# A change to a kernel

A Trainium2 kernel in raw Bass. Each change is traced through the code before it is run; then its result is given, and at the end why.

## The inputs

From the reference program:

~~~python
kernel_name = 'mk_seq_postln_d2_jaxref_r8_41e072'
~~~

The reference program's inputs, by name, type and shape:

~~~text
L0_attn_hidden_states: float32 [8, 256, 512]
L0_attn_q_a_w: float32 [512, 192]
L0_attn_q_a_norm_w: float32 [192]
L0_attn_q_b_w: float32 [192, 6144]
L0_attn_kv_a_w: float32 [512, 128]
L0_attn_kv_a_norm_w: float32 [64]
L0_attn_kv_b_w: float32 [64, 8192]
L0_attn_o_w: float32 [4096, 512]
L0_attn_idx_wq_w: float32 [512, 2048]
L0_attn_idx_wk_w: float32 [512, 128]
L0_attn_idx_weights_w: float32 [512, 16]
L0_ffn_gate_qweight: int32 [64, 1376]
L0_ffn_gate_scales: float16 [4, 1376]
L0_ffn_gate_zeros: int32 [4, 172]
L0_ffn_up_qweight: int32 [64, 1376]
L0_ffn_up_scales: float16 [4, 1376]
L0_ffn_up_zeros: int32 [4, 172]
L0_ffn_down_qweight: int32 [172, 512]
L0_ffn_down_scales: float16 [11, 512]
L0_ffn_down_zeros: int32 [11, 64]
L1_attn_Wq: float32 [512, 512]
L1_attn_Wk: float32 [128, 512]
L1_attn_Wv: float32 [128, 512]
L1_attn_Wo: float32 [512, 512]
L1_attn_bo: float32 [512]
L1_ffn_W: float32 [512, 512]
L1_ffn_lora_A: float32 [32, 512]
L1_ffn_lora_B: float32 [512, 32]
L1_ffn_magnitude: float32 [512]
~~~

## The kernel

This version passes the check below. Parts that the changes do not touch are left out, as marked.

~~~python
from contextlib import ExitStack
import numpy as np
import concourse.bass as bass
from concourse import mybir
F32 = mybir.dt.float32
F16 = mybir.dt.float16
BF16 = mybir.dt.bfloat16
I32 = mybir.dt.int32
U16 = mybir.dt.uint16
F32R = mybir.dt.float32r
ALU = mybir.AluOpType
ACT = mybir.ActivationFunctionType
AX = mybir.AxisListType
P = 128
B, S, D = 8, 256, 512
TOK = B * S
NT = TOK // P
# ... lines 18 to 53 left out
def build_in(nc, ctx, a, out):
    pe, act, dve, pool, sync = nc.tensor, nc.scalar, nc.vector, nc.gpsimd, nc.sync
    sems = {}
    def sem(name):
        if name not in sems:
            sems[name] = ctx.enter_context(nc.semaphore(name))
        return sems[name]
# ... lines 61 to 140 left out
    ffn = ExitStack()
    sq = packed[:, 0:KT * D].rearrange("p (k n) -> p k n", k=KT)
    la = sb(ffn, "la", [R, D])
    lb = sb(ffn, "lb", [R, D])
    ones = sb(ffn, "ones", [P, P])
    d16 = [sb(ffn, f"d16{i}", [P, 512], F16) for i in range(3)]
    wtmp = sb(ffn, "wtmp", [P, D])
    cdiag = wtmp[:].rearrange("p (k n) -> p k n", k=KT)
    colnorm = sb(ffn, "colnorm", [P, D])
    nib = sb(ffn, "nib", [P, 512], U16)
    ints = sb(ffn, "ints", [P, 2, FM, KT, P], F32R)
    mag = sb(ffn, "mag", [P, KT])
    ccol = sb(ffn, "ccol", [P, KT])
    gs16 = sb(ffn, "gs16", [P, 2, FM, KT], F16)
    gs = sb(ffn, "gs", [P, 2, FM, KT])
    Wdh = sb(ffn, "Wdh", [P, FM, D], F32R)
    Wdl = sb(ffn, "Wdl", [P, FM, D], F32R)
    x1h = sb(ffn, "x1h", [P, KT, QUARTER], F32R)
    x1l = sb(ffn, "x1l", [P, KT, QUARTER], F32R)
    gate = [sb(ffn, f"gate{i}", [P, QUARTER]) for i in range(2)]
    up = [sb(ffn, f"up{i}", [P, QUARTER]) for i in range(2)]
    half = [sb(ffn, f"half{i}", [P, QUARTER]) for i in range(2)]
    inter = sb(ffn, "inter", [P, QUARTER])
    HELD = 3
    inth = [sb(ffn, f"inth{i}", [P, QUARTER], F32R) for i in range(HELD)]
    intl = [sb(ffn, f"intl{i}", [P, QUARTER], F32R) for i in range(HELD)]
    y16 = [sb(ffn, f"y16{i}", [P, D], F16) for i in range(4)]
    ffn.close()
# ... lines 169 to 202 left out
    Wfl = sb(gqa, "Wfl", [P, KT, D], F32R)
# ... lines 204 to 236 left out
    def tensor_index():
# ... lines 238 to 283 left out
        def folds(b, g):
# ... lines 285 to 288 left out
            elif g == 1:
                tensor_fold_q(0, 1, (sem("fold_q"), 1))
            elif g == 2:
# ... lines 292 to 427 left out
    def tensor_down(s, half):
# ... lines 429 to 434 left out
        for i in (2 * half, 2 * half + 1):
            cols = slice(i * P, (i + 1) * P)
            if m == 0 and q >= 1:
                pe.wait_ge(sem("y16"), 4 * (q - 1) + i + 1)
# ... lines 439 to 444 left out
            elif half == 1 and i == 3:
                ins.then_inc(sem("down_part"), 1)
    def tensor_ffn():
        def x1_transpose(t):
            if t >= 4 and t % 4 < 2:
                pe.wait_ge(sem("y_act"), 2 * (2 * FM * (t // 4) - 1) + t % 4 + 1)
            elif t >= 4:
# ... lines 452 to 455 left out
        def products(s, kind):
# ... lines 457 to 460 left out
            for k in range(KT):
                if m == 0 and kind == 0:
                    pe.wait_ge(sem("x1T"), 4 * q + 4)
                elif k < 2:
# ... lines 465 to 498 left out
        for q in range(4):
            for m in range(FM):
# ... lines 501 to 515 left out
                elif s == ADAPT + 6:
                    norm_total()
                elif s == ADAPT + 8:
                    norm_spread()
    def tensor_gqa():
# ... lines 521 to 560 left out
                pe.wait_ge(sem("y16"), NT - 3)
# ... lines 562 to 566 left out
        def sequence_work(b, step, starting=False):
            if step in (1, 5):
                x2_transpose(2 * b + (step == 5))
            if step == 6:
                qkv_k(b, PJ, starting)
            if step == 7:
                qkv_v(b, ALT[b] if starting else PJ, starting)
            if step in (8, 9, 14, 15):
                g = (8, 9, 14, 15).index(step)
                qkv_q(b, g, ALT[b] if starting and g % 2 else PJ, starting)
# ... lines 577 to 601 left out
            if t in (0, 2) and h == 0:
                pe.wait_ge(sem("kones"), b + 1)
            for blk in range(2):
                if i >= 1:
                    pe.wait_ge(sem("gexp"), 2 * (i - 1) + blk + 1)
                pe.matmul(PS[:, GT + blk, :], ks[b % 2][0:100, h // 2, h % 2, blk * P:(blk + 1) * P],
                          qs[b % 2][0:100, h // 2, :, j * P:(j + 1) * P], start=True, stop=True).then_inc(sem("gst"), 1)
        def g_attend(t, u, blk):
            b = t // 2
            if blk == 0:
                if t == NT - 1 and u == 1:
                    pe.wait_ge(sem("gexp"), 16 * NT)
                if t % 2 == 0 and u == 0:
                    pe.wait_ge(sem("v32"), b + 1)
            for c in range(4):
                m = pe.matmul(PS[32 * c:32 * c + 32, GY, :], v32[b % 3][:, blk, 4 * u + c, :],
                              gp[4 * u + c][:, blk, :], start=(blk == 0), stop=(blk == 1))
            if blk == 1:
                m.then_inc(sem("gpv"), 1)
        def g_normalise(t, u):
            pe.wait_ge(sem("yraw"), 2 * t + u + 1)
            misc_take()
            for g in range(G):
                m = pe.transpose(PS[:, TB2, g * P:(g + 1) * P], yraw[u][:, g * P:(g + 1) * P], ident[:])
            m.then_inc(sem("ytok_ps"), 1)
            misc_free[0] = (sem("ytok"), 2 * t + u + 1)
        def g_output(t, part):
            if part == 0:
                pe.wait_ge(sem("yT"), t + 1)
                if t == 0:
                    pe.wait_ge(sem("linear_lo"), 2 * KT)
                if t >= 1:
                    pe.wait_ge(sem("lin_added"), t)
            for k in range(2 * part, 2 * part + 2):
                pe.matmul(PS[:, OUT, :], yTh[:, k, :], woh[:, k, :], start=(k == 0), stop=False)
                pe.matmul(PS[:, OUT, :], yTh[:, k, :], wol[:, k, :], start=False, stop=False)
                m = pe.matmul(PS[:, OUT, :], yTl[:, k, :], woh[:, k, :], start=False, stop=(k == KT - 1))
            if part == 1:
                m.then_inc(sem("g_out"), 1)
        def linear2(t, part):
            if part == 0:
                pe.wait_ge(sem("x3T"), t + 1)
                pe.wait_ge(sem("gqa_added"), t + 1)
            for k in range(2 * part, 2 * part + 2):
                pe.matmul(PS[:, OUT, :], x3Th[:, k, :], Wfh[:, k, :], start=(k == 0), stop=False)
                pe.matmul(PS[:, OUT, :], x3Th[:, k, :], Wfl[:, k, :], start=False, stop=False)
                m = pe.matmul(PS[:, OUT, :], x3Tl[:, k, :], Wfh[:, k, :], start=False, stop=(k == KT - 1))
            if part == 1:
                m.then_inc(sem("lin"), 1)
        def tile_work(t, h):
            p = t - 1
            if h < 2:
                if h == 0 and p >= 1:
                    linear1(p - 1)
                if p >= 0:
                    g_attend(p, 1, h)
            if h == 2 and p >= 0:
                g_normalise(p, 1)
            if h in (2, 3) and p >= 1:
                linear2(p - 1, h - 2)
            if h == 3 and p >= 0:
                y_transpose(p)
            if h in (4, 5):
                if t < NT:
                    g_attend(t, 0, h - 4)
                if p >= 0:
                    g_output(p, h - 4)
            if h == 6 and t < NT:
                g_normalise(t, 0)
        x2_transpose(0)
        tensor_down(LAST - 1, 0)
        x2_transpose(1)
        tensor_down(LAST - 1, 1)
        for step in range(6, 10):
            sequence_work(0, step, starting=True)
        tensor_down(LAST, 0)
        tensor_down(LAST, 1)
        for step in range(10, 16):
            sequence_work(0, step, starting=True)
        for step in range(10):
# ... lines 682 to 689 stand in the diff
        pe.wait_ge(*bank1_free[1])
        pe.wait_ge(sem("y16"), NT)
        for i in range(8 * NT):
            t, h = divmod(i, 8)
            b, step = divmod(i, 16)
            transposed_scores(i)
            if i + AHEAD < 8 * NT:
                row_maxima(i + AHEAD)
            tile_work(t, h)
            if b + 2 < B:
                sequence_work(b + 2, step)
            if i + AHEAD < 8 * NT and (i + AHEAD) % 8 == 7:
                max_rows((i + AHEAD) // 8)
        for h in range(6):
            tile_work(NT, h)
        linear1(NT - 1)
        for part in range(2):
            linear2(NT - 1, part)
    def tensor_program():
        tensor_index()
        tensor_attention()
        tensor_ffn()
        tensor_gqa()
    def scalar_fold(c, name, k, hi, src):
        if c >= 2:
            act.wait_ge(sem("oproj"), (c - 1) * NT)
        act.activation(hi, src, ACT.Copy).then_inc(sem(name), 1)
    def scalar_fold_q(c, k):
        act.wait_ge(sem("fold_qk"), 2 * c + k + 1)
        scalar_fold(c, "fold_q_hi", k, heads((Wh0, Wh1)[k][c % 2][:])[:, :, 0:KVR], heads(PS[:, MISC, 0:256]))
    def scalar_fold_pe(c):
        act.wait_ge(sem("wt_q"), 48 * (c + 1))
        for k in range(2):
            scalar_fold(c, "fold_pe_hi", k, heads((Wh0, Wh1)[k][c % 2][:])[:, :, KVR:P], heads(wt_pe[:, k, :]))
    def scalar_fold_o(c, p):
        act.wait_ge(sem("fold_vo"), 2 * c + p + 1)
        scalar_fold(c, "fold_o_hi", p, Woh[c % 2][:, p, :], PS[:, MISC, :])
    def scalar_index():
        def queries(n):
            act.wait_ge(sem("idx_q"), n + 1)
            act.activation(iqT[n % 2][:], PS[:, 1 + n % 2, :], ACT.Copy).then_inc(sem("iqT"), 1)
        def relus(n):
            for u in (2 * n, 2 * n + 1):
                act.wait_ge(sem("idx_scores"), u + 1)
                if u >= 3:
                    act.wait_ge(sem("idx_acc"), 2 * u - 4)
                act.activation(rel[u % 3][:], PS[:, 3 + u % 4, :], ACT.Relu).then_inc(sem("relu"), 1)
        def squares(t):
            act.wait_ge(sem("a1"), t + 1)
            act.activation(junk[:, 0:QR], PS[:, LB, 0:QR], ACT.Square, scale=float(QR ** -0.5),
                           accum_out=ssq[:, 0:1]).then_inc(sem("ssq"), 1)
            act.wait_ge(sem("ssq"), 2 * t + 1)
            act.activation(junk[:, 0:KVR], PS[:, LB, QR:QR + KVR], ACT.Square, scale=float(KVR ** -0.5),
                           accum_out=ssq[:, 1:2]).then_inc(sem("ssq"), 1)
        def latents_T(t):
            act.wait_ge(sem("latT_ps"), t + 1)
            act.activation(qh0[:, t, :], PS[:, LB, 0:P], ACT.Copy)
            act.activation(q1s[0:HALF, t, :], PS[0:HALF, LB, 2 * P:3 * P], ACT.Copy)
            act.activation(kT[:, t, :], PS[:, LB, P:2 * P], ACT.Copy).then_inc(sem("kT"), 1)
        def folds(b, g):
            if b == B - 1 and g < 2:
                scalar_fold_q(0, g)
            elif b == B - 1:
                scalar_fold_o(0, g - 2)
        for b in range(B):
            if b:
                latents_T(2 * b - 1)
            queries(4 * b)
            queries(4 * b + 1)
            squares(2 * b)
            relus(4 * b)
            folds(b, 0)
            queries(4 * b + 2)
            latents_T(2 * b)
            relus(4 * b + 1)
            folds(b, 1)
            queries(4 * b + 3)
            squares(2 * b + 1)
            for g in (2, 3):
                relus(4 * b + g)
# ... lines 770 to 816 left out
    def scalar_ffn():
# ... lines 818 to 852 left out
        def y_half(t):
            act.wait_ge(sem("down"), t + 1)
            if t >= 4:
                act.wait_ge(sem("ffn_added"), t - 3)
            act.activation(y16[t % 4][:], PS[:, DB + t % 4, :], ACT.Copy).then_inc(sem("y16"), 1)
# ... lines 858 to 881 left out
                    weight_hi(m)
                if q and m == 1:
                    y_half(4 * q - 4)
                    y_half(4 * q - 3)
                if ADAPT < s <= ADAPT + KT:
                    lora_square(s - ADAPT - 1)
        return inter_hi, y_half
    def scalar_gqa(inter_hi, y_half):
        def transposed(name, t, dst):
            act.wait_ge(sem(name + "_ps"), t + 1)
            act.activation(dst, PS[:, TB2, :].rearrange("p (k n) -> p k n", k=KT), ACT.Copy).then_inc(sem(name), 1)
        def x2_transposed(t):
            transposed("x2T", t, x2T[:, :, (t % 2) * P:(t % 2 + 1) * P])
        def x3_transposed(t):
            if t >= 1:
                act.wait_ge(sem("lin"), t)
            act.wait_ge(sem("x3T_ps"), t + 1)
            act.activation(x3Th[:], PS[:, TB2, :].rearrange("p (k n) -> p k n", k=KT), ACT.Copy).then_inc(sem("x3Th"), 1)
        def y_transposed(t):
            if t >= 1:
                act.wait_ge(sem("g_out"), t)
            act.wait_ge(sem("yT_ps"), t + 1)
            act.activation(yTh[:], PS[:, TB2, :].rearrange("p (k n) -> p k n", k=KT), ACT.Copy).then_inc(sem("yTh"), 1)
        def weights_hi():
            act.wait_ge(sem("down"), NT)
            for k in range(KT):
                act.activation(Wfh[:, k, :], Wf[:, k, :], ACT.Copy).then_inc(sem("linear_hi"), 1)
            act.wait_ge(sem("wo"), 32)
            for k in range(KT):
                act.activation(woh[:, k, :], wo[k], ACT.Copy).then_inc(sem("linear_hi"), 1)
        def v_parts(b, bank):
            act.wait_ge(sem("v_ps"), b + 1)
            if b < 3:
                act.wait_ge(sem("v32_ones"), b + 1)
            act.activation(v32[b % 3][:, :, :, 0:HD],
                           PS[:, bank, 0:S].rearrange("p (b h d) -> p b h d", b=2, d=HD), ACT.Copy).then_inc(sem("v32"), 1)
        def q_parts(b, g, bank):
            act.wait_ge(sem("q_ps"), G * b + g + 1)
            if b >= 1 and g == 0:
                for p2 in range(KVH // 2):
                    act.wait_ge(sem(f"qs{p2}"), 48 * b)
            act.activation(qhi[:, g, :], PS[:, bank, 0:S], ACT.Copy, scale=float(HD ** -0.5)).then_inc(sem("qhi"), 1)
        def sequence_work(b, step, starting=False):
            if step in (1, 5):
                x2_transposed(2 * b + (step == 5))
            if step == 7:
                v_parts(b, ALT[b] if starting else PJ)
            if step in (8, 9, 14, 15):
                g = (8, 9, 14, 15).index(step)
                q_parts(b, g, ALT[b] if starting and g % 2 else PJ)
        def exps(i):
            t, h = divmod(i, 8)
            if t >= 1 and h % 4 == 0:
                act.wait_ge(sem("gpv"), 2 * (t - 1) + h // 4 + 1)
            if t == 0 and h < 2:
                act.wait_ge(sem("linear_lo"), KT + 2 * h + 2)
            for blk in range(2):
                act.wait_ge(sem("gst"), 2 * i + blk + 1)
                act.activation(gp[h][:, blk, :], PS[:, GT + blk, :], ACT.Exp).then_inc(sem("gexp"), 1)
        def evacuate(t, u):
            act.wait_ge(sem("gpv"), 2 * t + u + 1)
            if t == 0 and u == 0:
                act.wait_ge(sem("linear_lo"), KT)
            act.activation(yraw[u], PS[:, GY, :], ACT.Copy).then_inc(sem("yraw"), 1)
        def tile_work(t, h):
            p = t - 1
            if h == 0 and p >= 1:
                x3_transposed(p - 1)
            if h == 1 and p >= 0:
                evacuate(p, 1)
            if h == 3 and p >= 0:
                y_transposed(p)
            if h == 5 and t < NT:
                evacuate(t, 0)
        for step in range(6):
            sequence_work(0, step, starting=True)
        inter_hi(LAST)
        for step in range(6, 14):
            sequence_work(0, step, starting=True)
        for t in range(NT - 4, NT):
# ... lines 962 to 970 stand in the diff
            exps(i)
            tile_work(t, h)
            if b + 2 < B:
                sequence_work(b + 2, step)
        for h in range(6):
            tile_work(NT, h)
        x3_transposed(NT - 1)
    def scalar_program():
        scalar_index()
        scalar_attention()
        scalar_gqa(*scalar_ffn())
    settled = [0]
    def settle(ins):
        settled[0] += 1
        ins.then_inc(sem("vector_settled"), 1)
        dve.wait_ge(sem("vector_settled"), settled[0])
    def vector_fold(c, name, lo, hi, src):
        dve.tensor_tensor(lo, src, hi.bitcast(F32), ALU.subtract).then_inc(sem(name), 1)
    def vector_fold_q(c, k):
        dve.wait_ge(sem("fold_q_hi"), 2 * c + k + 1)
        lo, hi = (heads(W[k][c % 2][:])[:, :, 0:KVR] for W in ((Wl0, Wl1), (Wh0, Wh1)))
        vector_fold(c, "fold_q", lo, hi, heads(PS[:, MISC, 0:256]))
    def vector_fold_pe(c):
        for k in range(2):
            dve.wait_ge(sem("fold_pe_hi"), 2 * c + k + 1)
            lo, hi = (heads(W[k][c % 2][:])[:, :, KVR:P] for W in ((Wl0, Wl1), (Wh0, Wh1)))
            vector_fold(c, "fold_pe", lo, hi, heads(wt_pe[:, k, :]))
    def vector_fold_o(c, p):
        dve.wait_ge(sem("fold_o_hi"), 2 * c + p + 1)
        vector_fold(c, "fold_o", Wol[c % 2][:, p, :], Woh[c % 2][:, p, :], PS[:, MISC, :])
    def vector_topk(b, n):
        acc = accs[b % 2][:]
        if n == 0:
            dve.wait_ge(sem("idx_acc"), IH * (b + 1))
            dve.scalar_tensor_tensor(acc, acc, float(ID ** -0.5), causal1[:], ALU.mult,
                                     ALU.add).then_inc(sem("topk"), 1)
        elif n <= ROUNDS:
            dve.wait_ge(sem("topk"), (2 * ROUNDS + 1) * b + 2 * n - 1)
            dve.max(top8[:], acc).then_inc(sem("topk"), 1)
            dve.wait_ge(sem("topk"), (2 * ROUNDS + 1) * b + 2 * n)
            dve.match_replace(acc, top8[:], acc, TAKEN).then_inc(sem("topk"), 1)
        else:
            dve.wait_ge(sem("topk"), (2 * ROUNDS + 1) * (b + 1))
            dve.tensor_scalar(mask1[:, b, :], acc, (TAKEN + NOT_CAUSAL) / 2, MASKED,
                              ALU.is_gt, ALU.mult).then_inc(sem("mask1"), 1)
    def vector_layer_add(stage, t, bank, tag):
        dve.tensor_tensor(X[:, t, :], X[:, t, :], bank, ALU.add).then_inc(sem(tag + "_added"), 1)
    def vector_layer_norm(stage, t, bank, tag):
        vector_layer_add(stage, t, bank, tag)
        vector_layer_stats(stage, t, tag)
    def vector_layer_stats(stage, t, tag):
        n = norm_number(stage, t)
        k = n % 4
        x = X[:, t, :]
        if stage >= 2 and t >= 2:
            dve.wait_ge(sem(tag + "_normed"), t - 1)
        elif stage >= 2:
            dve.wait_ge(sem("ffn_normed"), NT - 3 + n % 4)
        elif t >= 4:
            dve.wait_ge(sem(tag + "_normed"), t - 3)
        elif stage == 1:
            dve.wait_ge(sem("attn_normed"), NT - 3 + t)
        dve.wait_ge(sem(tag + "_added"), t + 1)
        settle(dve.bn_stats(stat[:, k, :], x))
        settle(dve.bn_aggr(mv[:, k, :], stat[:, k, :]))
        dve.tensor_scalar(stat[:, k, 0:1], mv[:, k, 1:2], EPS, None, ALU.add).then_inc(sem("ln_var"), 1)
    def vector_index():
        dve.memset(minus_half[:], -0.5).then_inc(sem("minus_half"), 1)
        def keys(b):
            dve.wait_ge(sem("idx_keys"), b + 1)
            dve.tensor_copy(ikT[b % 2][:], PS[:, 0, 0:S])
            dve.tensor_scalar(iw[b % 2][:], PS[:, 0, S:S + IH], float(IH ** -0.5), None,
                              ALU.mult).then_inc(sem("iw"), 1)
        def weigh(b, g):
            for u in (8 * b + 2 * g, 8 * b + 2 * g + 1):
                dve.wait_ge(sem("relu"), u + 1)
                for h in range(2):
                    head = 2 * (u % 8) + h
                    acc, w = accs[b % 2][:], iw[b % 2][:, head:head + 1]
                    r = rel[u % 3][:, h * S:(h + 1) * S]
# ... lines 1051 to 1087 left out
        def folds(b, g):
            if b == B - 1 and g < 2:
                vector_fold_q(0, g)
            elif b == B - 1:
# ... lines 1092 to 1198 left out
    def vector_ffn():
# ... lines 1200 to 1256 left out
        def norm_add(t):
            dve.wait_ge(sem("y16"), t + 1)
            vector_layer_add(1, t, y16[t % 4][:], "ffn")
# ... lines 1260 to 1269 left out
        for q in range(4):
            for m in range(FM):
# ... lines 1272 to 1300 left out
                elif q and 2 <= m <= 9:
                    vector_layer_stats(1, 4 * q - 5 + m // 2, "ffn")
                if ADAPT <= s < ADAPT + KT:
                    lora_product(s - ADAPT)
                elif s == ADAPT + 6:
                    norm_root()
                elif s == ADAPT + 7:
                    norm_spread()
                elif s == ADAPT + 8:
                    norm_take()
                elif ADAPT + 9 < s <= ADAPT + 9 + KT:
# ... lines 1312 to 1315 left out
    def vector_gqa(norm_add):
        def spare_rows(i):
            dve.tensor_copy(ks[i][96:100], kones_f[96:100].unsqueeze(1)
                            .broadcast_to([4, KVH // 2, 2, S])).then_inc(sem("kones"), 1)
# ... lines 1320 to 1327 left out
            dve.wait_ge(sem("klr"), b + 1)
            for p in range(2):
                dve.tensor_scalar(khi[:, p, :], khr[:].bitcast(F32), hpar[:, p:p + 1], None, ALU.mult)
                dve.tensor_scalar(klo[:, p, :], klr[:], hpar[:, p:p + 1], None, ALU.mult).then_inc(sem("klo"), 1)
        def q_parts(b, g, bank):
            dve.wait_ge(sem("qhi"), G * b + g + 1)
            if b >= 1 and g == 0:
                for p2 in range(KVH // 2):
                    dve.wait_ge(sem(f"qs{p2}"), 48 * b)
            dve.scalar_tensor_tensor(qlo[:, g, :], bank[:, 0:S], float(HD ** -0.5), qhi[:, g, :].bitcast(F32),
                                     ALU.mult, ALU.subtract).then_inc(sem("qlo"), 1)
        def sequence_work(b, step, starting=False):
            if step == 6:
                k_parts(b, PS[:, PJ, :])
            if step in (8, 9, 14, 15):
                g = (8, 9, 14, 15).index(step)
                q_parts(b, g, PS[:, ALT[b] if starting and g % 2 else PJ, :])
        def row_maxima(i):
            t, r = divmod(i, 8)
            p2, g0 = r // 2, 2 * (r % 2)
            if t >= 2 and r == 0:
                dve.wait_ge(sem("mT"), t - 1)
            for g in (g0, g0 + 1):
                a_ = g % 2
                dve.wait_ge(sem("gs"), 2 * i + a_ + 1)
                dve.tensor_reduce(gmax[t % 2][:, :, p2, g], PS[:, GS + a_, :].rearrange("p (h n) -> p h n", h=2),
                                  AX.X, ALU.max, negate=True).then_inc(sem("gmax"), 1)
        def max_rows(t):
            dve.wait_ge(sem("mT_ps"), t + 1)
            dve.tensor_copy(mT[:], PS[0:KVH * G, TB2, 0:P]).then_inc(sem("mT"), 1)
            if t >= 2:
                dve.wait_ge(sem(f"mrow{t % 2}"), 32 * (t // 2))
            dve.wait_ge(sem("mT"), t + 1)
            settle(dve.tensor_copy(mhi[t % 2][:], mT[:]))
            dve.tensor_tensor(mlo[t % 2][:], mT[:], mhi[t % 2][:].bitcast(F32), ALU.subtract).then_inc(sem("mlo"), 1)
        def divide(t, u):
            y = PS[:, TB2, :].rearrange("p (g h d) -> p g h d", g=G, d=32)
            dve.wait_ge(sem("ytok_ps"), 2 * t + u + 1)
            settle(dve.reciprocal(grs[:].unsqueeze(3), y[:, :, :, HD:HD + 1]))
            dst = ytok[t % 2][:, u * 256:(u + 1) * 256].rearrange("p (h g d) -> p g h d", g=G, d=HD)
            for g in range(G):
                m = dve.tensor_tensor(dst[:, g], y[:, g, :, 0:HD],
                                      grs[:, g].unsqueeze(2).broadcast_to([P, 4, HD]), ALU.mult)
            m.then_inc(sem("ytok"), 1)
        def normalise(stage, t, tag):
            n = norm_number(stage, t)
            dve.wait_ge(sem("ln_rstd"), n + 1)
            dve.tensor_scalar(X[:, t, :], X[:, t, :], mv[:, n % 4, 0:1], rstd[:, n % 4, :], ALU.subtract,
                              ALU.mult).then_inc(sem(tag + "_normed"), 1)
        def g_output(t):
            dve.wait_ge(sem("g_out"), t + 1)
            dve.wait_ge(sem("x_bo"), t + 1)
            vector_layer_norm(2, t, PS[:, OUT, :], "gqa")
            if t == NT - 1:
                normalise(2, t, "gqa")
        def linear2(t):
            dve.wait_ge(sem("lin"), t + 1)
            vector_layer_norm(3, t, PS[:, OUT, :], "lin")
            if t == NT - 1:
                normalise(3, t, "lin")
        def x3_lo(t):
            dve.wait_ge(sem("x3Th"), t + 1)
            dve.tensor_tensor(x3Tl[:], PS[:, TB2, :].rearrange("p (k n) -> p k n", k=KT), x3Th[:].bitcast(F32),
                              ALU.subtract).then_inc(sem("x3T"), 1)
        def y_lo(t):
            dve.wait_ge(sem("yTh"), t + 1)
            dve.tensor_tensor(yTl[:], PS[:, TB2, :].rearrange("p (k n) -> p k n", k=KT), yTh[:].bitcast(F32),
                              ALU.subtract).then_inc(sem("yT"), 1)
        def tile_work(t, h):
            p = t - 1
            if h == 0 and p >= 1:
                x3_lo(p - 1)
            if h == 2 and p >= 0:
                divide(p, 1)
            if h == 3 and p >= 0:
                y_lo(p)
            if h == 3 and p >= 1:
                linear2(p - 1)
            if h == 5 and p >= 0:
                g_output(p)
# ... lines 1408 to 1420 stand in the diff
        for step in range(8, 10):
# ... lines 1422 to 1429 stand in the diff
            t, h = divmod(i, 8)
            b, step = divmod(i, 16)
# ... lines 1432 to 1437 stand in the diff
                max_rows((i + AHEAD) // 8)
        for h in range(6):
            tile_work(NT, h)
        x3_lo(NT - 1)
        linear2(NT - 1)
    def vector_program():
        vector_index()
        vector_attention()
        vector_gqa(vector_ffn())
    def gpsimd_rstd(n):
        pool.wait_ge(sem("ln_var"), n + 1)
        pool.tensor_tensor(rstd[:, n % 4, :], stat[:, n % 4, 0:1], minus_half[:, 0:1], ALU.pow).then_inc(sem("ln_rstd"), 1)
    def gpsimd_layer_norm(stage, t, tag):
        n = norm_number(stage, t)
        gpsimd_rstd(n)
        pool.wait_ge(sem("ln_rstd"), n + 1)
        pool.tensor_scalar(X[:, t, :], X[:, t, :], mv[:, n % 4, 0:1], rstd[:, n % 4, :], ALU.subtract,
                           ALU.mult).then_inc(sem(tag + "_normed"), 1)
    def gpsimd_index():
        pool.wait_ge(sem("minus_half"), 1)
        for t in range(NT):
            pool.wait_ge(sem("ssq_eps"), t + 1)
            pool.tensor_tensor(lrstd[:], ssq[:], minus_half[:], ALU.pow).then_inc(sem("lrstd"), 1)
        index_done(pool)
    def gpsimd_attention():
        def rotate(u):
            p, hp = divmod(u, 2)
            pool.wait_ge(sem("q_turned"), u + 1)
            if p >= 2:
                pool.wait_ge(sem("scores"), 2 * p - 2)
            if u >= 4:
                pool.wait_ge(sem("prob"), u - 3)
            pool.tensor_tensor(qT[p % 2][KVR:P, 2 * hp:2 * hp + 2, :], r1[u % 2][KVR:P], r2[u % 2][KVR:P],
                               ALU.add).then_inc(sem("q_pe"), 1)
        def divide(i):
            nk = P * (i % 2 + 1)
            pool.wait_ge(sem("rsum"), i + 1)
            pool.wait_ge(sem("q_pe"), min(i + 4, N))
            p = prob[i % 3][:, :, 0:nk]
            pool.tensor_tensor(p, p, rsum[i % 3][:].unsqueeze(2).broadcast_to([P, HC, nk]), ALU.mult).then_inc(sem("prob"), 1)
        for u in range(3):
            rotate(u)
        for i in range(N + 5):
            if 1 <= i <= N:
                divide(i - 1)
            if i + 3 < N:
                rotate(i + 3)
            if (NC - 1) * NT + 4 <= i < N + 4:
                pool.wait_ge(sem("q_pe"), min(i + 4, N))
                gpsimd_rstd(i - 4 - (NC - 1) * NT)
        attention_done(pool)
    def gpsimd_ffn():
        def weight(m):
            n = unit_at[(2, m)]
            pool.wait_ge(sem("diff"), n + 1)
            pool.wait_ge(sem(f"gsc{n % RING}"), 16 * (m + 1))
            if m:
                pool.wait_ge(sem("weight_lo"), m)
            pool.tensor_tensor(wtmp[:], d16[2][:], gsc[n % RING], ALU.mult).then_inc(sem("weight"), 1)
        def weight_lo(m):
            pool.wait_ge(sem("weight_hi"), m + 1)
            pool.tensor_tensor(Wdl[:, m, :], wtmp[:], Wdh[:, m, :].bitcast(F32), ALU.subtract).then_inc(sem("weight_lo"), 1)
        for q in range(4):
            for m in range(FM):
                s = q * FM + m
                if q == 0:
                    weight(m)
                    weight_lo(m)
                if q and 2 <= m <= 9 and m % 2:
                    gpsimd_layer_norm(1, 4 * q - 5 + m // 2, "ffn")
                if s == ADAPT:
                    pool.memset(ones[:], 1.0).then_inc(sem("ones"), 1)
                if s == ADAPT + 6:
                    pool.wait_ge(sem("adapt_dve"), 1)
                    pool.tensor_tensor(ccol[:], ccol[:], minus_half[:, 0:1].broadcast_to([P, KT]),
                                       ALU.pow).then_inc(sem("ccol_p"), 1)
                    pool.wait_ge(sem("ccol_p"), 1)
                    pool.tensor_tensor(ccol[:], ccol[:], mag[:], ALU.mult).then_inc(sem("ccol_p"), 1)
    def gpsimd_gqa():
        products_done(pool)
# ... lines 1518 to 1531 stand in the diff
            pool.wait_ge(sem("x2T"), t + 1)
            pool.tensor_tensor(X[:, t, :], X[:, t, :], bo_b[:], ALU.add).then_inc(sem("x_bo"), 1)
        for t in range(NT + 1):
            p = t - 1
            if p >= 0:
                add_bias(p)
            if p >= 1:
                gpsimd_layer_norm(3, p - 1, "lin")
            if 0 <= p < NT - 1:
                gpsimd_layer_norm(2, p, "gqa")
        gpsimd_rstd(norm_number(2, NT - 1))
        gpsimd_rstd(norm_number(3, NT - 1))
    def gpsimd_program():
        gpsimd_index()
        gpsimd_attention()
        gpsimd_ffn()
        gpsimd_gqa()
    xT_view = rows_of(a["xT"])
    out_view = out.rearrange("(t p) n -> p t n", p=P)
    def sync_fold(c):
        if c >= 1:
            sync.wait_ge(sem("fold_pe"), 2 * c)
            sync.wait_ge(sem("fold_vo"), 2 * c)
        hs = slice(HC * c, HC * (c + 1))
        sync.dma_start(wt_qn[:], a["qnT"][:, hs, :]).then_inc(sem("wt_q"), 16)
        sync.dma_start(wt_k[:], a["wkT"][:, hs, :]).then_inc(sem("wt_q"), 16)
        sync.dma_start(wt_pe[:], a["q_pe_w"][:, :, c * HC * ROPE:(c + 1) * HC * ROPE]
                       .rearrange("a p n -> p a n")).then_inc(sem("wt_q"), 16)
        sync.dma_start(wt_v[:], a["wvT"][:, hs, :]).then_inc(sem("wt_o"), 16)
        sync.dma_start(wt_o[:], a["o_w"].rearrange("(h p) n -> p h n", p=P)[:, hs, :]).then_inc(sem("wt_o"), 16)
    def sync_index():
        def load_xT(b):
            if b >= 2:
                sync.wait_ge(sem("a1"), 2 * (b - 2) + 2)
            sync.dma_start(XT[b % 2][:], xT_view[:, :, b * S:(b + 1) * S]).then_inc(sem(f"xT{b % 2}"), 16)
        sync.dma_start(ident[:], a["ident"]).then_inc(sem("tables"), 16)
        load_xT(0)
        sync.dma_start(wk_i[:], rows_of(a["wk_i"])).then_inc(sem("wk_i"), 16)
        sync.dma_start(ww_i[:], rows_of(a["ww_i"])).then_inc(sem("wk_i"), 16)
        def load_wq_i(g):
            sync.dma_start(wq_i[:, :, g * 512:(g + 1) * 512],
                           rows_of(a["wq_i"])[:, :, g * 512:(g + 1) * 512]).then_inc(sem(f"wq_i{g}"), 16)
        for g in range(2):
            load_wq_i(g)
        sync.dma_start(causal1[:], a["causal1"]).then_inc(sem("tables"), 16)
        sync.dma_start(mask0[:], a["mask0"]).then_inc(sem("tables"), 16)
        sync.dma_start(a1w[:], rows_of(a["a1w"])).then_inc(sem("tables"), 16)
        sync.dma_start(rc[:], a["rope_c"].rearrange("(j p) n -> p j n", p=P)).then_inc(sem("tables"), 16)
        sync.dma_start(rs[:], a["rope_s"].rearrange("(j p) n -> p j n", p=P)).then_inc(sem("tables"), 16)
        sync.dma_start(qrope[KVR:P], a["q_rope"]).then_inc(sem("tables"), 16)
        sync.dma_start(wq_b[:], a["q_norm"].partition_broadcast(P)).then_inc(sem("tables"), 16)
        sync.dma_start(wkv_b[:], a["kv_norm"].partition_broadcast(P)).then_inc(sem("tables"), 16)
        sync.dma_start(nib_par[:], a["nib_par"]).then_inc(sem("tables"), 16)
        for g in range(2, 4):
            load_wq_i(g)
        load_xT(1)
        for b in range(B):
            if b + 2 < B:
                load_xT(b + 2)
            if b == 0:
                sync_fold(0)
                sync.dma_start(zraw[:], a["zrep"]).then_inc(sem("zraw"), 16)
                sync.dma_start(zsh[:], a["zsh"].partition_broadcast(UNITS)).then_inc(sem("zraw"), 16)
                sync.wait_ge(sem("z_step"), 3)
                sync.dma_start(zeros_dram, z16[:]).then_inc(sem("zeros"), 16)
        index_done(sync)
    def sync_attention():
        xtok_view = a["x"].rearrange("(t p) n -> p t n", p=P)
        for q in range(4):
            sync.dma_start(X[:, 4 * q:4 * q + 4, :], xtok_view[:, 4 * q:4 * q + 4, :]).then_inc(sem(f"x{q}"), 16)
        for c in range(1, NC):
            sync_fold(c)
    def sync_ffn():
        def load_unit(n):
            v, i = order[n], n % RING
            sync.dma_start(qpack[i], a["qpack"][v]).then_inc(sem(f"unit{i}"), 16)
            sync.dma_start(zrep[i], zeros_dram[v].partition_broadcast(P)).then_inc(sem(f"unit{i}"), 16)
            if v >= 2 * FM:
                if v > 2 * FM:
                    sync.wait_ge(sem("weight"), v - 2 * FM)
# ... lines 1612 to 1760 left out
~~~

## The check

Each version is built for the chip and then run in the instruction-level simulator with its race detector on. The run must end, and the outputs must be finite and agree with the reference within bounds. A version can fail by a data race, a semaphore race, a deadlock, NaN or inf, wrong values, a read of memory that it has not written, or a refusal by the build. The simulator fills memory that was never written with NaN and refuses most reads of bytes that still belong to an earlier tile. The race detector takes semaphore waits and drains, with what follows from them, as order. Queue order serves between TensorE's matmuls and transposes, except in the row-tile case below; on another engine it does not order a compute instruction's write after an earlier compute instruction's read, whatever the distance. It also counts as data races, when nothing orders them, two engines on one PSUM bank and 32-partition quadrant, reads included; two matmuls from different row tiles of one tiling mode into one bank and quadrant; and two Pool instructions in which different Q7 cores both read or both write the same 16 partitions, the cores being counted from each operand's start partition. A wait on an engine's compute instruction covers its earlier compute instructions. Most reads of SBUF or PSUM bytes last written under another tensor's name are refused, padding included.

## Change 1, to the kernel above

~~~diff
--- before.py
+++ after.py
@@ -682,8 +682,8 @@
             sequence_work(1, step, starting=True)
         for i in range(AHEAD):
             row_maxima(i)
-            if 2 <= i < 8:
-                sequence_work(1, 8 + i, starting=True)
+            if i in (1, 3):
+                sequence_work(1, 14 + i // 2, starting=True)
             if i % 8 == 7:
                 max_rows(i // 8)
         pe.wait_ge(*bank1_free[0])
@@ -962,9 +962,11 @@
             y_half(t)
         for step in range(14, 16):
             sequence_work(0, step, starting=True)
-        for step in range(16):
+        for step in range(10):
             sequence_work(1, step, starting=True)
         weights_hi()
+        for step in range(14, 16):
+            sequence_work(1, step, starting=True)
         for i in range(8 * NT):
             t, h = divmod(i, 8)
             b, step = divmod(i, 16)
@@ -1408,13 +1410,13 @@
             if h == 6 and t < NT:
                 divide(t, 0)
         dve.wait_ge(sem("gqa_tables"), 48)
-        for step in range(16):
+        for step in range(10):
+            sequence_work(0, step, starting=True)
+        spare_rows(0)
+        for step in range(10, 16):
             sequence_work(0, step, starting=True)
         for t in range(NT - 4, NT):
             norm_add(t)
-            vector_layer_stats(1, t, "ffn")
-            if t < NT - 2:
-                spare_rows(t - NT + 4)
             if t == NT - 3:
                 for step in range(8):
                     sequence_work(1, step, starting=True)
@@ -1422,8 +1424,8 @@
             sequence_work(1, step, starting=True)
         for i in range(AHEAD):
             row_maxima(i)
-            if 2 <= i < 8:
-                sequence_work(1, 8 + i, starting=True)
+            if i in (1, 3):
+                sequence_work(1, 14 + i // 2, starting=True)
             if i % 8 == 7:
                 max_rows(i // 8)
         for i in range(8 * NT):
@@ -1432,6 +1434,10 @@
             if i + AHEAD < 8 * NT:
                 row_maxima(i + AHEAD)
             tile_work(t, h)
+            if i < 4:
+                vector_layer_stats(1, NT - 4 + i, "ffn")
+            elif i == 4:
+                spare_rows(1)
             if b + 2 < B:
                 sequence_work(b + 2, step)
             if i + AHEAD < 8 * NT and (i + AHEAD) % 8 == 7:
@@ -1518,14 +1524,15 @@
         for i in range(3):
             pool.memset(v32[i][:, :, :, HD + 1:32], 0.0)
             pool.memset(v32[i][:, :, :, HD:HD + 1], 1.0).then_inc(sem("v32_ones"), 1)
-        for t in range(NT - 4, NT):
-            gpsimd_layer_norm(1, t, "ffn")
+        pool.wait_ge(sem("ffn_added"), NT)
         for k in range(KT):
             pool.wait_ge(sem("linear_hi"), k + 1)
             pool.tensor_tensor(Wfl[:, k, :], Wf[:, k, :], Wfh[:, k, :].bitcast(F32), ALU.subtract).then_inc(sem("linear_lo"), 1)
         for k in range(KT):
             pool.wait_ge(sem("linear_hi"), KT + k + 1)
             pool.tensor_tensor(wol[:, k, :], wo[k], woh[:, k, :].bitcast(F32), ALU.subtract).then_inc(sem("linear_lo"), 1)
+        for t in range(NT - 4, NT):
+            gpsimd_layer_norm(1, t, "ffn")
         def add_bias(t):
             if t == 0:
                 pool.wait_ge(sem("gqa_tables"), 48)
~~~

### Trace

1. The hunks, in order.
- PE, prologue: q work for sequence 1 (steps 14, 15) goes from `row_maxima` trips 6, 7 to trips 1, 3. Banks PJ and ALT[1], sem `q_ps`.
- ACT: sequence 1 runs `range(10)`, then `weights_hi`, then steps 14, 15. Buffers Wfh, woh, qhi; sems `linear_hi`, `qhi`.
- DVE: `spare_rows(0)` goes after step 9 of sequence 0; `vector_layer_stats(1, t)` and both `spare_rows` leave the `norm_add` loop.
- DVE, prologue: the same 1/3 change as on PE.
- DVE, main loop: stats for tiles 12..15 at i=0..3, `spare_rows(1)` at i=4.
- Pool: a wait on `ffn_added` NT is new, and the four layer norms go after the Wfl and wol loops.

2. PE step coverage. Old trips `2 <= i < 8` gave steps 10..15; the new trips give 14 + 1//2 = 14 and 14 + 3//2 = 15. In the printed `sequence_work` the steps doing work are 1, 5, 6, 7, 8, 9, 14, 15, so 10..13 are empty on PE, ACT and DVE. The totals of `q_ps`, `qhi` and `qlo` for sequence 1 stay at four. g=2 goes to PJ and g=3 to ALT[1] on all three engines, so the banks agree.

3. Could that q work deadlock? PE trip 1 issues `qkv_q(1, 2)`, taking `q_ps` to 7. ACT has q 4 and 5 done, runs `weights_hi`, then waits for `q_ps` 7. DVE trip 1 waits `qhi` 7. `weights_hi` waits `down` NT, issued by PE long before, and `wo` 32. The first has no dependence on DVE trip 1. The sync lines that issue the wo load are left out; whether that load sits behind a wait for `qlo` 8 or `ffn_normed` cannot be read. No printed line closes a cycle.

4. qhi reuse. ACT `q_parts(1, g)` waits `qs{p2}` at 48*1 when g == 0, and this stands before g=2 and g=3 in ACT program order. DVE has the same wait for qlo. Moving g=2 and g=3 keeps them after g=0 on each engine, so the DMA reads of sequence 0 stay covered.

5. The removed stats. For t=12, n%4 takes one of four slots and the wait is `ffn_normed` 9; for t=15 it is 12. Tiles 8..11 are normed by pool in q=3 at m=3, 5, 7, 9, giving 12. The four stats therefore proceed without any of their own norms. `ffn_added` t+1 is waited on again inside the function, so bn_stats sees the sum. `settle` counts in DVE trace order and remains consistent after the move.

6. Pool against DVE. Pool now reaches `gpsimd_layer_norm(1, 12)` after 2*KT subtractions. It waits `ln_var` n+1, made by DVE at main trip 0. DVE trip 0 first does `row_maxima(AHEAD)`, needing `gs` from PE trip 0. PE trip 3 needs `gexp` from exps(2) at most. ACT exps(0) waits `linear_lo` KT+2, exps(1) KT+4. Those subtractions stand before the norms on pool, so no cycle appears. Had the norms stayed first with the stats moved, exps would have been blocked; the order of the two moves prevents it.

7. Order of norms. The first stage 2 stats are from `g_output(0)` at t=1, h=5, i=13. Stage 1 stats finish at i=3, so `ln_var` counts keep the order 12..15 then stage 2. Stage 2 stats of tiles 0 and 1 wait `ffn_normed` NT-3+n%4 before reusing a slot; pool raises these before `add_bias(0)`. `x_bo` 1 then follows `x2T` 1, already met. The chain moves.

8. Consumers of X tiles 12..15. Main-loop `sequence_work(b + 2, 1)` reaches tile 12 at b=4, i=65. Pool's norms can run as soon as trips 0..3 of DVE have issued, far earlier. `x2_transpose`'s own wait is in left-out lines, but it is untouched.

9. Does Wfl now overwrite live y16? Formerly the four norms ahead of it implied all adds. The new line `pool.wait_ge(sem("ffn_added"), NT)` waits for the increment of the fourth `vector_layer_add`, which reads `y16[t % 4]`. A wait on a DVE compute instruction covers its earlier compute instructions, so all y16 reads are finished. ACT's y16 writes precede through `y16` NT. Wd reads precede through `linear_hi`, which follows `down` NT. This is closed.

10. Does earlier `weights_hi` lose an order? Formerly ACT passed `q_ps` 7 first, after PE's trip-6 `row_maxima`, probably behind DVE's adds. Now DVE's `norm_add(14)` and `norm_add(15)` may still be reading y16 while ACT writes Wfh and woh. If those overlay y16, it is a race. Their allocations are left out; only Wfl is printed, and it is the buffer given an `ffn_added` wait. Open, without a printed overlap.

11. `spare_rows(0)` earlier. Formerly it followed DVE `q_parts(0, 3)` with `qhi` 4, which ACT issues after `y_half(15)`, hence after `down` 16. Now it follows only `qhi` 2, before `tensor_down(LAST)` is certain to be over. ks[0][96:100] is safe if ks overlays neither inth, Wdh nor y16. The allocation is left out. Its source kones_f is covered by `gqa_tables` 48 ahead of the loop. The write follows `k_parts(0)`, whose product feeds ks[0], so the bytes are plausibly free.

12. `spare_rows(1)` at i=4. PE waits `kones` b+1: 1 at t=0, 2 at t=2, i=16. DVE reaches i=4 without needing PE trip 16. The order spare 0 then spare 1 keeps each count meaning the right buffer. All `kones` increments come from DVE, so no semaphore race arises.

13. Legality. No new operand or instruction form appears; the pool wait is a sequencer wait, and the moved pool instructions touch SBUF only.

14. Weighing. No certain fault was found. The remaining doubts are overlays of ks[0], Wfh and woh, and the place of the wo load, all unseen. The riskiest new access is pool's write of Wfl over FFN memory, closed by `pool.wait_ge(sem("ffn_added"), NT)`. The forecast is a pass, with a data race as the leading alternative.

Verdict before the run: it passes the check (chance of passing: 69 in 100).

### Result

The version passed the check. It also gave the right result on a Trainium2 chip.

## Why change 1 passed

A near version failed with a data race:

~~~text
RaceCondition: Single-core race (core 0)
WRITE(Wfl) without proper synchronization with prior op READ(y162) which is DVE instruction #2937, but this WRITE is only synchronized with DVE instructions through #2932.
Prior Instruction I-18839 : DVE TensorTensor wait:S[y16]>=15 out=[dt.float32@X_set+7168:[[8192, 128], [1, 512]]] in=[dt.float32@X_set+7168:[[8192, 128], [1, 512]], dt.float16@y162_set:[[512, 128], [1, 512]]] op=AluOpType.add  update:S[ffn_added]++1
[cut]
~~~

From that version to this one:

~~~diff
--- before.py
+++ after.py
@@ -1525,4 +1525,5 @@
             pool.memset(v32[i][:, :, :, HD + 1:32], 0.0)
             pool.memset(v32[i][:, :, :, HD:HD + 1], 1.0).then_inc(sem("v32_ones"), 1)
+        pool.wait_ge(sem("ffn_added"), NT)
         for k in range(KT):
             pool.wait_ge(sem("linear_hi"), k + 1)
~~~

The place most easily broken is Pool's write of Wfl, whose bytes, as the near version's race shows, overlay y162. In the old order `gpsimd_layer_norm(1, t, "ffn")` for tiles 12 to 15 stood before the Wfl loop. Each waits on `ln_var`, which DVE raises only after its add has read `y16[t % 4]`, so those norms ordered all four adds first. The change moves them behind both subtraction loops and takes that order away.

What remained was `pool.wait_ge(sem("linear_hi"), k + 1)`. ACT raises it after `down` NT, and its last `y_half` waits `ffn_added` only to 12. In the near version Wfl was ordered with DVE through #2932, while #2937, the add waiting `S[y16]>=15` (tile 14), still read y162. The one differing line, `pool.wait_ge(sem("ffn_added"), NT)`, waits for the 16th add. By the check's rule, a wait on an engine's compute instruction covers its earlier compute instructions.

The move must go with the stats: with the norms ahead of Wfl, `exps(0)` would wait for `linear_lo` KT+2 behind norms whose stats come at trips 0 to 3. DVE trip 1 needs PE trip 1, which waits `gexp` from `exps(0)` (not run).

The trace in hindsight. Step 9 decided it: it asked whether Wfl overwrites live y16 and closed it with the `ffn_added` wait, the very line the near version lacks. Step 6 rightly closed the Pool, ACT and DVE cycle. 

Step 9 took the overlap of Wfl and y16 as a suspicion, and the message confirms it for y162. Steps 3, 10 and 11 rested on left-out lines: the place of the wo load, and the overlays of Wfh, woh and ks[0]. The simulator pass settles that none gives a deadlock or a reported race in this version. It does not tell whether those buffers share bytes with y16 or are ordered some other way. Step 11's ground, that k_parts(0) "feeds ks[0]", was partly a guess, since those lines are left out. The correct chip run is a separate result.

To carry over. When norms or stats are moved behind writes to reused SBUF, list which reads their waits had ordered, and look for a direct wait on the last such read before the first overwriting instruction; then check that the moved waits close no cycle.
